# A change to a kernel

A Trainium2 kernel in raw Bass. Each change is traced through the code before it is run; then its result is given, and at the end why.

## The kernel

This version passes the check below. Parts that the changes do not touch are left out, as marked.

~~~python
from contextlib import ExitStack
import concourse.bass as bass
from concourse import mybir
F32 = mybir.dt.float32
BF16 = mybir.dt.bfloat16
I32 = mybir.dt.int32
U32 = mybir.dt.uint32
F32R = mybir.dt.float32r
ALU = mybir.AluOpType
ACT = mybir.ActivationFunctionType
AX = mybir.AxisListType
P = 128
EPS = 1e-5
def network(nc, x, adj, W_w, W_b, a_w, a_b, ln_w, ln_b, F_W, F_b, G_w, G_b,
            R_w, R_b, E_g, E_b, E_W1, E_b1, E_W2, E_b2, out):
    B, N, D = x.shape
    assert N == P and D == P
    TILES = 8
    STREAMS = B // TILES
    ITERS = 30
    STEPS = STREAMS * ITERS
    NE = R_w.shape[1]
# ... lines 23 to 26 left out
    PAIRS = len(COUPLES)
    SLAB = P
    WEIGHT, TOKEN, VAR, MEAN = D, D + 2, D + 3, D + 4
    ROW = D + 5
    EXP_F, EXP_E = D, D + 1
    REGION = SLAB + TOKENS
    EACH = 12
# ... lines 34 to 36 left out
    HELD, RING = 5, 4
# ... lines 38 to 42 left out
    with ExitStack() as ctx:
        def sb(name, shape, dt=F32):
            return ctx.enter_context(nc.sbuf_tensor(name, shape, dt))
        def sem(name):
            return ctx.enter_context(nc.semaphore(name))
        psum = ctx.enter_context(nc.psum_tensor("psum", [P, 8, 512], F32))
# ... lines 49 to 55 left out
        GW, NW = D + 2, D + 2
        psF = ring[0]
        h_parts = [(range(0, 6), banks_of(2, GW)), (range(6, 8), bank_of(2, GW))]
        n_parts = [(range(0, 6), banks_of(5, NW)), (range(6, 8), bank_of(5, NW))]
        psQ, psM = ring[1], ring[2]
        psL = psum[:, 6, 0:TILES * NE].rearrange("p (t e) -> p t e", e=NE)
# ... lines 62 to 65 left out
        resid_all = sb("resid", [P, STREAMS, TILES, D])
        resid = [resid_all[:, s] for s in range(STREAMS)]
        state = [sb(f"state{s}", [P, TILES, ROW]) for s in range(STREAMS)]
        values = [t[:, :, 0:D] for t in state]
        turned_all = sb("turned", [P, 4, TILES, D])
        turned = [turned_all[:, j] for j in range(4)]
        adjT_all = sb("adjT", [P, HELD + RING, TILES, N])
# ... lines 73 to 79 stand in the diff
        shift = [sb(f"shift{j}", [P, 2, TILES]) for j in range(4)]
# ... lines 81 to 87 stand in the diff
        act_tick = sb("act_tick", [P, 1])
        ident = sb("ident", [P, P])
        ones_bf = sb("ones_bf", [P, P], BF16)
        tri = sb("tri", [P, P], BF16)
        wr = sb("wr", [P, NE])
        wr_c = sb("wr_c", [P, NE])
        br_b = sb("br_b", [P, NE])
        descend = sb("descend", [P, NE])
# ... lines 96 to 101 left out
        ids = sb("ids", [P, B], I32)
        logits = [sb(f"logits{j}", [P, TILES, NE]) for j in range(2)]
# ... lines 104 to 131 left out
        def part(t, first, n):
            return t.rearrange("p t d -> p (t d)")[:, first:first + n]
# ... lines 134 to 139 left out
        ones_f = part(prep_a, 6 * P, P)
        w_ffn_plain = part(prep_a, 7 * P, P)
        centred = by_tile(part(prep_b, 0, 2 * P), 2)
        lnb_wide = part(prep_b, 2 * P, P)
        wb_wide = part(prep_b, 3 * P, P)
        cols_in = part(prep_b, 4 * P, 4)
        ab_b = part(prep_b, 4 * P + 4, 1)
        sums = part(prep_b, 4 * P + 8, 4)
# ... lines 148 to 154 stand in the diff
            return adjT_all[:, first:first + n].rearrange("p s t d -> p (s t d)")
        WB = H + D
        w1_all = over_resid(0, 5).rearrange("p (e h) -> p e h", e=NE)
        fold_wide = over_resid(5, 1).rearrange("p (e d) -> p e d", e=NE)
        b1_rows = over_resid(6, 1)[0:NE, 0:H]
        w2_all = over_resid(10, 4).rearrange("p (e c d) -> p e c d", e=NE, c=HC)
# ... lines 161 to 163 left out
        normed = [over_resid(15, 1)[:, D * (4 + j):D * (5 + j)] for j in range(2)]
        y_sum = [over_resid(15, 1)[:, D * (6 + j):D * (7 + j)] for j in range(2)]
# ... lines 166 to 172 stand in the diff
        sorted_rows = nc.dram_tensor("sorted_rows", (PAIRS * REGION + SLAB, ROW), F32, kind="Internal").ap()
        adjT_dram = nc.dram_tensor("adjT_dram", (AWAY, P, TILES * N), F32, kind="Internal").ap()
# ... lines 175 to 178 left out
        prep_v = sem("prep_v")
        prep_t = sem("prep_t")
        x_in = [sem(f"x_in{s}") for s in range(STREAMS)]
# ... lines 182 to 186 left out
        x_stats_done = sem("x_stats_done")
        x_var_ready = sem("x_var_ready")
        x_pow = sem("x_pow")
        x_scaled = sem("x_scaled")
        x_flip = sem("x_flip")
        x_turned = sem("x_turned")
# ... lines 193 to 198 stand in the diff
        x1_stats_done = sem("x1_stats_done")
        x1_var_ready = sem("x1_var_ready")
# ... lines 201 to 216 left out
        x2_var_ready = sem("x2_var_ready")
        x2_pow = sem("x2_pow")
# ... lines 219 to 222 left out
        q_copied = sem("q_copied")
        mix_psum = sem("mix_psum")
# ... lines 225 to 236 stand in the diff
        exps = sem("exps")
        hot_ready = sem("hot_ready")
        rank_psum = sem("rank_psum")
        slots_ready = sem("slots_ready")
        scattered = sem("scattered")
        fold_ready = sem("fold_ready")
# ... lines 243 to 249 stand in the diff
        experts_in = [sem(f"experts_in{j}") for j in range(4)]
        slab_in = [sem(f"slab_in{q}") for q in range(EACH)]
# ... lines 252 to 261 left out
        y_ready = sem("y_ready")
        y_stored = [sem(f"y_stored{q}") for q in range(4)]
# ... lines 264 to 271 stand in the diff
        def halves(v):
            return v.rearrange("p (i h) -> p i h", h=2)
        def of_stats(t, which):
            return t[:, :, :].rearrange("p i (h e) -> p i h e", h=2)[:, :, :, which]
# ... lines 276 to 288 left out
        X_LAG, H_LAG, NUM_LAG, X1_LAG, H0_LAG = 1, 2, 3, 4, 5
# ... lines 290 to 293 left out
        PEELED = PEEL_EACH * (GNN0_SLOTS - PEEL_FROM)
        Q_LAG, MIX_LAG, X3_LAG, ROWS_LAG, ROUTE_LAG, RANK_LAG, PLACE_LAG = 1, 2, 3, 4, 5, 6, 7
# ... lines 296 to 302 stand in the diff
            for lag in lags:
                j = k - lag
# ... lines 305 to 308 left out
        def weights(queue, u):
            e = queue.value_load(slab_exp[0:1, u // 2, u % 2:u % 2 + 1], min_val=0, max_val=NE - 1)
# ... lines 311 to 313 left out
        def _(sp):
            for dst, src in loads:
                sp.dma_start(dst, src).then_inc(weights_in, 16)
            for s in range(STREAMS):
                sp.dma_start(resid[s], xv[s]).then_inc(x_in[s], 16)
                sp.dma_start(values[s], av[s]).then_inc(adj_in[s], 16)
                if s == 0:
                    for dst, src in late_loads:
                        sp.dma_start(dst, src).then_inc(weights_late, 16)
            for j in range(AWAY):
                s = HELD + j
                sp.wait_ge(adjT_ready, s + 1)
                sp.dma_start(adjT_dram[j], adjT[adj_slot(s)].rearrange("p t d -> p (t d)")).then_inc(adj_away[j], 16)
# ... lines 327 to 331 left out
            for j in range(AWAY):
                s = HELD + j
                sp.wait_ge(adj_away[j], 16)
                sp.wait_ge(mix_psum, s - HELD + 1)
                sp.dma_start(adjT[late_slot(s)].rearrange("p t d -> p (t d)"), adjT_dram[j]).then_inc(adj_back[j], 16)
# ... lines 337 to 344 left out
            def load_rows(n):
# ... lines 346 to 348 left out
                at = sp.value_load(slab_row[0:1, n:n + 1], min_val=0, max_val=PAIRS * REGION)
                sp.dma_start(rows_in[n % EACH], sorted_rows[bass.ds(at, SLAB), :]).then_inc(slab_in[n % EACH], 16)
# ... lines 351 to 368 left out
        def _(pool):
# ... lines 370 to 387 left out
            def rsqrt(dst, src, done, n):
                nc.gpsimd.tensor_tensor(dst, src, minus_half[:, 0:src.shape[1]], ALU.pow).then_inc(done, 1)
                pool.wait_ge(done, n + 1)
            for k in range(STREAMS + X1_LAG):
# ... lines 392 to 398 stand in the diff
                                            ).then_inc(x_scaled, 1)
                if d is not None:
# ... lines 401 to 403 left out
                    rsqrt(x1_rstd[d % 4][:, :], x1_var[d % 4][:, :], x1_pow, d)
                    nc.gpsimd.tensor_tensor(halves(shift[d % 4][:, 0, :]), of_stats(x1_stats[d % 4], 1),
                                            halves(x1_rstd[d % 4][:, :]), ALU.mult).then_inc(shift_step, 1)
# ... lines 407 to 409 left out
            def iteration(base):
                for s in range(STREAMS):
                    pool.wait_ge(it_var, base + (s + 1))
                    nc.gpsimd.tensor_tensor(it_rstd[s % 8][:, :], it_vars[s % 4][:, :], minus_half[:, 0:TILES],
                                            ALU.pow).then_inc(it_pow, 1)
                    pool.wait_ge(it_pow, base + (s + 1))
                    nc.gpsimd.tensor_tensor(values[s][:, 0:POOL_TILES, :], values[s][:, 0:POOL_TILES, :],
                                            wide(it_rstd[s % 8][:, 0:POOL_TILES]), ALU.mult).then_inc(it_scaled, 1)
# ... lines 418 to 434 left out
            for low in range(NE - 1):
                n = NE - 1 - low
                nc.gpsimd.iota(pair_code[:, first:first + n], pattern=[[-1, n]], base=16 * (NE - low) + n,
                               channel_multiplier=0, allow_small_or_imprecise_dtypes=True)
                first += n
                last = low == NE - 2
                nc.gpsimd.memset(pair_steps[:, 2, first - 1:first], 0.0 if last else 1.0)
                done = nc.gpsimd.memset(pair_steps[:, 3, first - 1:first], 0.0 if last else float(low + 3 - NE))
# ... lines 443 to 482 stand in the diff
                pool.wait_ge(y_ready, n + 1)
                nc.gpsimd.indirect_dma_start(
# ... lines 485 to 487 left out
            for n in range(6):
                scale(n)
            for n in range(SLABS):
                if n + 6 < SLABS:
                    scale(n + 6)
                store(n)
        @block.vector
        def _(dve):
            chain = [0]
            def link(ins):
# ... lines 498 to 503 stand in the diff
            nc.vector.tensor_scalar(lnb_wide, ones_f, cols_in[:, 2:3], None, ALU.mult)
            link(nc.vector.tensor_tensor(centred[:, 1, :], wl[:, 1, :], lnw_b, ALU.mult))
            nc.vector.tensor_reduce(sums[:, 0:1], wl[:, 0, :], AX.X, ALU.add)
            link(nc.vector.tensor_reduce(sums[:, 1:2], centred[:, 1, :], AX.X, ALU.add))
            link(nc.vector.tensor_scalar(sums[:, 2:4], sums[:, 0:2], -1.0 / D, None, ALU.mult))
            nc.vector.tensor_scalar(centred[:, 0, :], wl[:, 0, :], sums[:, 2:3], None, ALU.add)
            link(nc.vector.tensor_scalar(centred[:, 1, :], centred[:, 1, :], sums[:, 3:4], None, ALU.add))
# ... lines 511 to 513 left out
            nc.vector.tensor_copy(w_gnn0[:, D:GW], ring[1][:, 0, 0:2])
            dve.wait_ge(weights_late, 16 * len(late_loads))
            nc.vector.tensor_copy(crow[:, 0, D:D + 1], ring[1][:, 0, 8:9])
            nc.vector.tensor_tensor(crow[:, 0, D + 1:D + 2], ring[1][:, 0, 9:10], ab_b, ALU.add)
# ... lines 518 to 523 stand in the diff
            link(nc.vector.tensor_tensor(crow[:, 1, 0:D], ring[3][:, 0, :], bias_rows[:, 1, 0:D], ALU.add))
            for piece in range(3):
                link(nc.vector.tensor_copy(cpart[:, piece, :, :], crow))
                if piece < 2:
                    link(nc.vector.tensor_tensor(crow, crow, cpart[:, piece, :, :], ALU.subtract))
            for piece in range(3):
                row = slice(32 * piece, 32 * piece + 1)
                nc.vector.tensor_copy(h_bias[row, :, :],
                                      cpart[row, piece, 0, :].unsqueeze(1).to_broadcast([1, 3, GW]))
                for j in range(2):
                    last = nc.vector.tensor_copy(bias_mv[j][row, :, :],
                                                 cpart[row, piece, 1 + j, 0:D].unsqueeze(1).to_broadcast([1, 4, P]))
            link(last)
            dve.wait_ge(prep_t, 3)
            nc.vector.tensor_copy(params[:, :, 0], ring[1][:, 4, 0:NE])
# ... lines 539 to 555 stand in the diff
                    if n is not None:
                        dve.wait_ge(silu_done, n + 1)
                        statistics(pair_stats[s % 4], values[s]).then_inc(it_stats, 1)
                    if m is not None:
                        dve.wait_ge(it_pow, m + 1)
                        for t in range(POOL_TILES, TILES):
                            last = nc.vector.tensor_scalar(values[r][:, t, :], values[r][:, t, :],
                                                           it_rstd[r % 8][:, t:t + 1], None, ALU.mult)
                        last.then_inc(it_scaled_v, 1)
                    if n is not None:
                        dve.wait_ge(it_stats, n + 1)
                        variance(it_vars[s % 4][:, :], pair_stats[s % 4]).then_inc(it_var, 1)
                    if tail:
                        dve.wait_ge(product, base + (k - STREAMS + 1))
                        nc.vector.tensor_tensor(resid[k], ring[k % 4], resid[k], ALU.add).then_inc(x2_ready, 1)
                        dve.wait_ge(x2_ready, k + 1)
                        statistics(x1_stats[k % 4], resid[k]).then_inc(x2_stats_done, 1)
# ... lines 573 to 579 stand in the diff
                                                       ALU.add).then_inc(state_read, 1)
                    else:
# ... lines 582 to 590 stand in the diff
                    for tiles, view in n_parts:
                        a, z = tiles[0], tiles[-1] + 1
                        if len(tiles) == 6:
                            last = nc.vector.tensor_tensor(
                                st[:, 0, a:z].rearrange("p (b t) -> p b t", b=2), view[:, :, :, D],
                                state[d][:, a:z, EXP_E].rearrange("p (b t) -> p b t", b=2), ALU.mult)
                        else:
                            last = nc.vector.tensor_tensor(st[:, 0, a:z], view[:, :, D], state[d][:, a:z, EXP_E],
# ... lines 599 to 603 left out
                    nc.vector.tensor_tensor(st[:, 2, :], st[:, 1, :], state[d][:, :, EXP_E], ALU.mult
                                            ).then_inc(soft_step, 1)
                    dve.wait_ge(soft_step, 3 * d + 3)
                    for t in range(TILES):
                        num = psum[:, 5 + t // 3, NW * (t % 3):NW * (t % 3) + D]
# ... lines 609 to 629 stand in the diff
                    variance(x1_var[d % 4][:, :], x1_stats[d % 4]).then_inc(x1_var_ready, 1)
# ... lines 631 to 636 left out
            def over_e(v, n=NE):
                return v.unsqueeze(2).to_broadcast([P, TILES, n])
            def over_t(v):
                return v.unsqueeze(1).to_broadcast([P, TILES, v.shape[1]])
            def linker(step_sem, first):
                at = [0]
                def linked(ins):
                    at[0] += 1
                    ins.then_inc(step_sem, 1)
                    dve.wait_ge(step_sem, first + at[0])
                return linked, at
            def finish_rows(s):
                dve.wait_ge(mix_psum, s + 1)
                nc.vector.scalar_tensor_tensor(values[s], psM, 0.0, resid[s], ALU.max, ALU.add).then_inc(x3_ready, 1)
                dve.wait_ge(x3_ready, s + 1)
                if s >= 4:
                    dve.wait_ge(columns_ready, s - 3)
                statistics(x1_stats[s % 4], values[s]).then_inc(x3_stats_done, 1)
            def row_variances(s):
# ... lines 656 to 667 stand in the diff
                    linked(nc.vector.tensor_tensor(cd, lg, over_e(tp[:, k, :]), ALU.is_ge))
                    if k == 1:
                        nc.vector.tensor_tensor(tp[:, 4, :], tp[:, 1, :], tp[:, 0, :], ALU.subtract)
                    linked(nc.vector.tensor_tensor(cd, cd, over_t(descend[:, :]), ALU.mult))
                    linked(nc.vector.tensor_reduce(tp[:, 2 + k, :], cd, AX.X, ALU.max))
                    if k == 0:
                        linked(nc.vector.tensor_tensor(cd, over_t(descend[:, :]), over_e(tp[:, 2, :]), ALU.is_equal))
                        linked(nc.vector.scalar_tensor_tensor(lg, cd, -1e30, lg, ALU.mult, ALU.add))
# ... lines 676 to 679 left out
                if s >= 4:
                    dve.wait_ge(rank_psum, s - 3)
# ... lines 682 to 686 left out
            def find_slots(s):
                ex, nm, pl = parts[s % 4], norms[s % 2], place[:, :, :]
                linked, at = linker(place_step, s * PLACE_STEPS)
                dve.wait_ge(exps, s + 1)
                linked(nc.vector.tensor_tensor(nm[:, 0, :], ex[:, 0, :], ex[:, 1, :], ALU.add))
                linked(nc.vector.reciprocal(nm[:, 1, :], nm[:, 0, :]))
                nc.vector.tensor_tensor(state[s][:, :, WEIGHT:WEIGHT + 2], ex[:, :, :].rearrange("p k t -> p t k"),
                                        nm[:, 1, :].unsqueeze(2).to_broadcast([P, TILES, 2]), ALU.mult)
                dve.wait_ge(rank_psum, s + 1)
                linked(nc.vector.tensor_tensor(pl, psR[:, 0:TILES, :], over_t(pair_end[:, :]), ALU.add))
                linked(nc.vector.tensor_tensor(pair_end[:, :], pair_end[:, :], psR[:, TILES, :], ALU.add))
                linked(nc.vector.tensor_tensor(pl, pl, hot[s % 4][:, :, :], ALU.mult))
                linked(nc.vector.tensor_reduce(rank[:, :], pl, AX.X, ALU.add))
                assert at[0] == PLACE_STEPS
                nc.vector.tensor_copy(slot[:, s, :], rank[:, :]).then_inc(slots_ready, 1)
            def fold_weights(e):
                dve.wait_ge(fold_psum, e + 1)
                nc.vector.scalar_tensor_tensor(w1_all[:, e, 0:H], w1_all[:, e, 0:H], params[:, e, 0:1], psW,
                                               ALU.mult, ALU.add).then_inc(w1_scaled, 1)
# ... lines 706 to 728 stand in the diff
                dve.wait_ge(table_step, table_at[0])
            steps = pair_steps[:, 1, :]
            nc.vector.tensor_scalar(part_of[:, :], slab_j[:, 0:1], 1.0 / P, None, ALU.mult)
            nc.vector.tensor_tensor(pair_steps[:, 4, 0:PAIRS - 1], pair_end[:, 1:PAIRS], pair_end[:, 0:PAIRS - 1],
                                    ALU.subtract)
            table(nc.vector.tensor_tensor(steps, pair_end[:, :], region_0[:, :], ALU.subtract))
            table(nc.vector.tensor_scalar(steps, steps, 1.0 / SLAB, 0.5 - 0.5 / SLAB, ALU.mult, ALU.add))
            table(nc.vector.tensor_scalar(steps, steps, float(1 << 23), None, ALU.add))
# ... lines 737 to 754 left out
            table(nc.vector.scalar_tensor_tensor(slab_from[:, :], slab_is[:, :, 0], float(REGION), slab_from[:, :],
                                                 ALU.mult, ALU.add))
            table(nc.vector.tensor_tensor(slab_last[:, :], slab_from[:, :], slab_last[:, :], ALU.min))
# ... lines 758 to 760 left out
            table(nc.vector.tensor_scalar(slab_has[:, :, 2], slab_is[:, :, 3], float(COUPLES[0][1]), None, ALU.add))
# ... lines 762 to 768 stand in the diff
                nc.vector.tensor_scalar(slab_row[:, own], psT[h][:, 0, :], float(P), None, ALU.mult)
                nc.vector.tensor_scalar(slab_skip[:, own], psT[h][:, 3, :], part_of[:, :], float(FAR),
                                        ALU.is_gt, ALU.mult)
                last = nc.vector.tensor_scalar(slab_exp[:, own, :].rearrange("p j k -> p k j"),
                                               psT[h][:, 1:3, :], float(P), None, ALU.mult)
            last.then_inc(tables_ready, 1)
            def normalize(i, o):
                rows = rows_in[o % EACH]
# ... lines 777 to 783 stand in the diff
                for x in range(2):
                    dve.wait_ge(y_psum, i * (2 * EACH) + (2 * o + x + 1))
                    nc.vector.tensor_tensor(y_sum[x], psY[x], w1_in_use[(2 * o + x) % 8][:, H:WB], ALU.add
# ... lines 787 to 807 left out
        def _(act):
            def iteration(base, peeled=False, tail=False, slots=range(STREAMS)):
                for k in slots:
# ... lines 811 to 814 left out
                    if peeled:
                        if k >= 4:
                            act.wait_ge(state_read, k - 3)
                        nc.scalar.activation(turned[k % 4], values[k], ACT.Tanh).then_inc(tanh_done, 1)
                    elif not tail:
                        act.wait_ge(product, base + (k - STREAMS + 1))
                        nc.scalar.activation(values[k], ring[k % 4], ACT.Tanh).then_inc(tanh_done, 1)
                    if l is not None:
                        act.wait_ge(state_read, l + 1)
                        nc.scalar.activation(values[v], values[v], ACT.Silu).then_inc(silu_done, 1)
# ... lines 825 to 829 left out
            for k in range(GNN0_SLOTS):
                a, e, b, h = in_flight(k, 0, H_LAG, X_LAG, H0_LAG)
                if a is not None:
                    act.wait_ge(adj_psum, a + 1)
                    if a >= HELD + RING:
                        act.wait_ge(adj_away[a - RING - HELD], 16)
                        act.wait_ge(num_psum, a - RING + 1)
                    nc.scalar.copy(adjT[adj_slot(a)], psF).then_inc(adjT_ready, 1)
                if e is not None:
                    act.wait_ge(h_psum, e + 1)
                    for tiles, view in h_parts:
                        a, z = tiles[0], tiles[-1] + 1
                        dst = state[e][:, a:z, EXP_F:EXP_E + 1]
                        if len(tiles) == 6:
                            nc.scalar.activation(dst.rearrange("p (b t) k -> p b t k", b=2), view[:, :, :, D:GW], ACT.Exp)
                        else:
                            nc.scalar.activation(dst, view[:, :, D:GW], ACT.Exp).then_inc(exp_ready, 1)
# ... lines 847 to 852 stand in the diff
                if k >= PEEL_FROM:
                    if k == PEEL_FROM:
                        nc.scalar.activation(act_tick[:, :], minus_half[:, 0:1], ACT.Silu)
# ... lines 856 to 859 left out
            with act.Fori(STREAMS, STEPS, STREAMS) as q:
# ... lines 861 to 867 stand in the diff
                if a is not None:
# ... lines 869 to 872 left out
                if b is not None:
                    act.wait_ge(q_psum, b + 1)
                    nc.scalar.copy(values[b], psQ).then_inc(q_copied, 1)
                if r is not None:
                    act.wait_ge(x3_stats_done, r + 1)
                    nc.scalar.copy(halves(state[r][:, :, MEAN]), of_stats(x1_stats[r % 4], 1)).then_inc(columns_ready, 1)
                if f is not None:
                    act.wait_ge(r_flip, f + 1)
# ... lines 881 to 886 stand in the diff
            for u in range(8):
# ... lines 888 to 893 left out
            def turn(i, o):
                act.wait_ge(slab_flip, i * EACH + (o + 1))
                nc.scalar.activation(turned_T[o % 4], psX[o % 2], ACT.Copy, bias=1.0).then_inc(slab_turned, 1)
# ... lines 897 to 909 left out
        def _(pe):
            pe.wait_ge(consts_ready, 1)
            pe.wait_ge(prep_v, 4)
# ... lines 913 to 919 left out
            pe.wait_ge(prep_v, 5)
# ... lines 921 to 927 stand in the diff
                return last
            def rows(dst, terms, bias=None):
                for bank in range(2):
                    if bias is not None:
                        nc.tensor.matmul(dst[:, 4 * bank:4 * bank + 4, :], ones_bf[:, :], bias_mv[bias][:, :, :],
# ... lines 933 to 939 left out
            for k in range(STREAMS + NUM_LAG):
                a, e, b, d = in_flight(k, 0, H_LAG, X_LAG, NUM_LAG)
                if a is not None:
# ... lines 943 to 946 left out
                        pe.wait_ge(x_turned, a - 1)
# ... lines 948 to 955 stand in the diff
                            n = min(3, TILES - t)
                            nc.tensor.matmul(dst[:, 0:n, :], ones_bf[:, :], h_bias[:, 0:n, :], start=True, stop=False,
                                             skip_group_check=True)
                        last = nc.tensor.matmul(dst[:, t % 3, :], turned[e % 4][:, t, :], w_gnn0[:, :], start=False,
                                                stop=True, skip_group_check=True)
                    last.then_inc(h_psum, 1)
                if b is not None:
                    pe.wait_ge(adjT_ready, min(k + 1, STREAMS))
                    pe.wait_ge(x_scaled, b + 1)
# ... lines 965 to 970 stand in the diff
                        last = nc.tensor.matmul(psum[:, 5 + t // 3, NW * (t % 3):NW * (t % 3) + D + 1],
                                                adjT[adj_slot(d)][:, t, :], state[d][:, t, 0:D + 1], start=True,
                                                stop=True, skip_group_check=True)
                    last.then_inc(num_psum, 1)
            def iteration(base, peeled=False, tail=False):
                for k in range(STREAMS):
                    (n, s), (m, r) = stages([FLIP_LAG, EVAC_LAG], k, base, peeled, tail)
                    if n is not None:
# ... lines 979 to 984 left out
                        flip(ring[s % 4], values[s]).then_inc(it_flip, 1)
# ... lines 986 to 994 left out
            def fold_sums(e):
                if e == 0:
                    pe.wait_ge(fold_ready, 2)
                    pe.wait_ge(experts_in[0], 16)
                else:
                    pe.wait_ge(w1_scaled, e)
                nc.tensor.matmul(psW, fold_wide[:, e, :], w1_all[:, e, 0:H], start=True, stop=False)
                nc.tensor.matmul(psW, ident[0:NE, e:e + 1].to_broadcast([NE, P]), b1_rows, start=False, stop=True
                                 ).then_inc(fold_psum, 1)
            for k in range(GNN1_SLOTS):
                a, b, f, d, h = in_flight(k, 0, Q_LAG, ROWS_LAG, MIX_LAG, RANK_LAG)
                if a is not None:
# ... lines 1007 to 1011 left out
                    else:
                        pe.wait_ge(r_turned, a - ROWS_LAG)
                    flip(psF, values[a]).then_inc(x2_flip, 1)
                if b is not None:
# ... lines 1016 to 1020 left out
                    rows(psQ, [(lambda t: turned[b % 3][:, t, :], lambda t: w_mix[:, 1, :])]).then_inc(q_psum, 1)
                if f is not None:
# ... lines 1023 to 1026 left out
                    flip(psF, values[f]).then_inc(r_flip, 1)
                if d is not None:
# ... lines 1029 to 1033 left out
                    if d < HELD or d >= HELD + AWAY:
                        mask = adjT[adj_slot(d)]
                    else:
                        pe.wait_ge(adj_back[d - HELD], 16)
# ... lines 1038 to 1043 stand in the diff
                        pe.wait_ge(x2_ready, STREAMS)
                    else:
                        pe.wait_ge(route_step, ROUTE_STEPS * (f - 1) + 1)
                    if k > RANK_LAG:
                        pe.wait_ge(place_step, (k - RANK_LAG - 1) * PLACE_STEPS + 4)
                    for t in range(TILES):
                        last = nc.tensor.matmul(psL[:, t, :], turned[3][:, t, :], wr_c[:, :], start=True, stop=True)
                    last.then_inc(logit_psum, 1)
                if h is not None:
                    pe.wait_ge(hot_ready, h + 1)
                    if h >= 1:
                        pe.wait_ge(place_step, (h - 1) * PLACE_STEPS + 4)
                    pe.wait_ge(route_step, ROUTE_STEPS * min(k - ROUTE_LAG, STREAMS - 1) + 1)
                    picks = hot[h % 4][:, :, :]
                    nc.tensor.matmul(psR[:, 0:TILES, :], tri[:, :], picks, start=True, stop=False, skip_group_check=True)
                    for t in range(TILES):
                        rest = TILES - t
                        last = nc.tensor.matmul(psR[:, t + 1:TILES + 1, :], ones_bf[:, :],
# ... lines 1062 to 1070 stand in the diff
            pe.wait_ge(tables_ready, 1)
            def expert_of(i, o):
                at = slab_exp[0:1, bass.ds(i * EACH + o // 2, 1), o % 2:o % 2 + 1].rearrange("p j k -> p (j k)")
                return pe.value_load(at, min_val=0, max_val=NE - 1)
            def turn(i, o):
                pe.wait_ge(rows_normed, i * EACH + (o + 1))
                nc.tensor.transpose(psX[o % 2], normed[o % 2], ident[:, :]).then_inc(slab_flip, 1)
# ... lines 1078 to 1106 left out
            pe.wait_ge(experts_in[1], 16 * NE)
# ... lines 1108 to 1135 left out
~~~

## The check

Each version is built for the chip and then run in the instruction-level simulator with its race detector on. The run must end, and the outputs must be finite and agree with the reference within bounds. A version can fail by a data race, a semaphore race, a deadlock, NaN or inf, wrong values, a read of memory that it has not written, or a refusal by the build. The simulator fills memory that was never written with NaN and refuses most reads of bytes that still belong to an earlier tile.

## Change 1, to the kernel above

~~~diff
--- before.py
+++ after.py
@@ -73,7 +73,8 @@
         adjT = [adjT_all[:, j] for j in range(HELD + RING)]
         pair_stats = [sb(f"pair_stats{j}", [P, TILES // 2, 6]) for j in range(4)]
         x1_stats = [sb(f"x1_stats{j}", [P, TILES // 2, 6]) for j in range(4)]
-        x_var = [sb(f"x_var{j}", [P, TILES]) for j in range(4)]
+        x_vars = sb("x_vars", [P, STREAMS, TILES])
+        x_var = [x_vars[:, j] for j in range(STREAMS)]
         x_rstd = [sb(f"x_rstd{j}", [P, TILES]) for j in range(4)]
         x1_var = [sb(f"x1_var{j}", [P, TILES]) for j in range(4)]
         x1_rstd = [sb(f"x1_rstd{j}", [P, TILES]) for j in range(4)]
@@ -81,7 +82,8 @@
         it_vars = [sb(f"it_vars{j}", [P, TILES]) for j in range(4)]
         it_rstd = [sb(f"it_rstd{j}", [P, TILES]) for j in range(8)]
         row_vars = [sb(f"row_vars{j}", [P, TILES]) for j in range(4)]
-        row_rstd = [sb(f"row_rstd{j}", [P, TILES]) for j in range(4)]
+        row_rstds = sb("row_rstds", [P, 4, 4, TILES])
+        row_log, row_guess, row_work, row_rstd = [[row_rstds[:, i, j] for j in range(4)] for i in range(4)]
         soft = [sb(f"soft{j}", [P, 3, TILES]) for j in range(2)]
         minus_half = sb("minus_half", [P, TILES])
         minus_one = sb("minus_one", [P, TILES])
@@ -148,7 +150,7 @@
         params_rows = part(prep_b, 5 * P, P)[0:2 * NE, :]
         bias_rows = by_tile(part(prep_c, 0, 3 * GW), 3)
         crow = by_tile(part(prep_c, 3 * GW, 3 * GW), 3)
-        cpart = sb("cpart", [P, 3, 3, GW], BF16)
+        cpart = part(adjT[HELD + 3], 0, 9 * GW // 2).bitcast(BF16).rearrange("p (a b d) -> p a b d", a=3, b=3)
         def over_resid(first, n):
             return resid_all[:, first:first + n].rearrange("p s t d -> p (s t d)")
         def over_adjT(first, n):
@@ -166,7 +168,8 @@
         w1_in_use = [over_adjT(0, 5)[:, WB * q:WB * (q + 1)] for q in range(8)]
         hidden = [by_tile(over_adjT(5, 2)[:, H * j:H * (j + 1)], HC) for j in range(4)]
         rows_in = [over_adjT(7, 2)[:, ROW * q:ROW * (q + 1)] for q in range(EACH)]
-        row_scale = [sb(f"row_scale{j}", [P, 1]) for j in range(EACH)]
+        row_scales = sb("row_scales", [P, EACH])
+        row_scale = [row_scales[:, j:j + 1] for j in range(EACH)]
         psX = [psum[:, j, 0:SLAB] for j in range(2)]
         psH = [by_tile(psum[:, 2 + j, :], HC) for j in range(4)]
         psY = [psum[:, 6 + j, 0:D] for j in range(2)]
@@ -193,6 +196,7 @@
         h_psum = sem("h_psum")
         exp_ready = sem("exp_ready")
         src_ready = sem("src_ready")
+        src_ready_a = sem("src_ready_a")
         num_psum = sem("num_psum")
         soft_step = sem("soft_step")
         x1_ready = sem("x1_ready")
@@ -225,12 +229,13 @@
         x3_ready = sem("x3_ready")
         x3_stats_done = sem("x3_stats_done")
         x3_var_ready = sem("x3_var_ready")
-        x3_pow = sem("x3_pow")
+        x3_root = sem("x3_root")
         columns_ready = sem("columns_ready")
         r_flip = sem("r_flip")
         r_turned = sem("r_turned")
         logit_psum = sem("logit_psum")
         route_step = sem("route_step")
+        root_step = sem("root_step")
         place_step = sem("place_step")
         pair_tables = sem("pair_tables")
         centred_logits = sem("centred_logits")
@@ -243,7 +248,6 @@
         fold_psum = sem("fold_psum")
         w1_scaled = sem("w1_scaled")
         table_step = sem("table_step")
-        diag_ready = sem("diag_ready")
         table_psum = sem("table_psum")
         tables_ready = sem("tables_ready")
         pads_in = sem("pads_in")
@@ -264,8 +268,9 @@
         xv = x.rearrange("(s t) n d -> s n t d", s=STREAMS)
         av = adj.rearrange("(s t) n d -> s n t d", s=STREAMS)
         out_rows = out.rearrange("b n d -> (b n) d")
-        ROUTE_STEPS, PLACE_STEPS = 15, 6
+        ROUTE_STEPS, ROOT_STEPS, PLACE_STEPS = 15, 4, 6
         prep_ready = [0]
+        table_at = [0]
         block = ctx.enter_context(nc.Block())
         def wide(v, n=D):
             return v.unsqueeze(2).to_broadcast([P, v.shape[1], n])
@@ -296,7 +301,7 @@
         GNN1_SLOTS = STREAMS + PLACE_LAG
         def not_first(i):
             return not isinstance(i, int) or i > 0
-        FOLD_FROM = STREAMS - 5
+        FOLD_FROM = STREAMS - 3
         def in_flight(k, *lags):
             return [k - lag if 0 <= k - lag < STREAMS else None for lag in lags]
         def stages(lags, k, base, peeled, tail):
@@ -392,7 +397,7 @@
                 c, d = in_flight(k, 0, X1_LAG)
                 if c is not None:
                     pool.wait_ge(x_var_ready, c + 1)
-                    rsqrt(x_rstd[c % 4][:, :], x_var[c % 4][:, :], x_pow, c)
+                    rsqrt(x_rstd[c % 4][:, :], x_var[c], x_pow, c)
                     pool.wait_ge(x_in[c], 16)
                     pool.wait_ge(adj_psum, c + 1)
                     nc.gpsimd.tensor_tensor(values[c], resid[c], wide(x_rstd[c % 4][:, :]), ALU.mult
@@ -443,40 +448,27 @@
             done.then_inc(pair_tables, 1)
             for s in range(STREAMS):
                 pool.wait_ge(x2_var_ready, s + 1)
-                rsqrt(x_rstd[s % 4][:, :], x_var[s % 4][:, :], x2_pow, s)
+                rsqrt(x_rstd[s % 4][:, :], x_var[s % 4], x2_pow, s)
+                nc.gpsimd.tensor_copy(state[s][:, :, TOKEN].bitcast(I32), ids[:, s * TILES:(s + 1) * TILES])
                 nc.gpsimd.tensor_tensor(values[s], resid[s], wide(x_rstd[s % 4][:, :]), ALU.mult
                                         ).then_inc(x2_scaled, 1)
-                nc.gpsimd.tensor_copy(state[s][:, :, TOKEN].bitcast(I32), ids[:, s * TILES:(s + 1) * TILES])
             def scatter(s, tiles):
                 for t in tiles:
                     nc.gpsimd.indirect_dma_start(
                         out=sorted_rows, in_=state[s][:, t, :], in_offset=None,
                         out_offset=bass.IndirectOffsetOnAxis(ap=slot[:, s, t:t + 1].bitcast(U32), axis=0),
                     ).then_inc(scattered, 16)
-            SCATTER_LAG = PLACE_LAG - X3_LAG
-            for k in range(STREAMS + SCATTER_LAG):
-                s, m = in_flight(k, 0, SCATTER_LAG)
-                if m is not None:
-                    pool.wait_ge(x3_pow, m + 1)
-                    pool.wait_ge(columns_ready, m + 1)
-                    pool.wait_ge(slots_ready, m + 1)
-                    scatter(m, range(TILES // 2))
-                if s is not None:
-                    c = s % 4
-                    if s >= 4:
-                        pool.wait_ge(route_step, ROUTE_STEPS * (s - 4) + 1)
-                    pool.wait_ge(x3_var_ready, s + 1)
-                    nc.gpsimd.tensor_tensor(row_rstd[c][:, :], row_vars[c][:, :], minus_half[:, :], ALU.pow
-                                            ).then_inc(x3_pow, 1)
-                if m is not None:
-                    scatter(m, range(TILES // 2, TILES))
+            for m in range(STREAMS):
+                pool.wait_ge(columns_ready, m + 1)
+                pool.wait_ge(slots_ready, m + 1)
+                scatter(m, range(TILES))
             def scale(n):
                 if n >= EACH:
                     pool.wait_ge(rows_normed, n - EACH + 1)
                 pool.wait_ge(slab_in[n % EACH], 16 * (n // EACH + 1))
                 nc.gpsimd.tensor_tensor(store_at[n % EACH][:, :], rows_in[n % EACH][:, TOKEN:TOKEN + 1].bitcast(I32),
                                         slab_skip[:, n:n + 1], ALU.add).then_inc(store_known, 1)
-                nc.gpsimd.tensor_tensor(row_scale[n % EACH][:, :], rows_in[n % EACH][:, VAR:VAR + 1], minus_half[:, 0:1],
+                nc.gpsimd.tensor_tensor(row_scale[n % EACH], rows_in[n % EACH][:, VAR:VAR + 1], minus_half[:, 0:1],
                                         ALU.pow).then_inc(scale_pow, 1)
             def store(n):
                 pool.wait_ge(store_known, n + 1)
@@ -498,6 +490,17 @@
                 chain[0] += 1
                 ins.then_inc(prep_v, 1)
                 dve.wait_ge(prep_v, chain[0])
+            def statistics(dst, src):
+                for i in range(TILES // 2):
+                    last = nc.vector.bn_stats(dst[:, i, :], src[:, 2 * i:2 * i + 2, :].rearrange("p t d -> p d t"))
+                return last
+            def variance(dst, src, scale=1.0 / D, offset=EPS):
+                return nc.vector.tensor_scalar(halves(dst), of_stats(src, 2), scale, offset, ALU.mult, ALU.add)
+            def x_statistics(c):
+                dve.wait_ge(x_in[c], 16)
+                statistics(pair_stats[c % 4], resid[c]).then_inc(x_stats_done, 1)
+                dve.wait_ge(x_stats_done, c + 1)
+                variance(x_var[c], pair_stats[c % 4]).then_inc(x_var_ready, 1)
             dve.wait_ge(weights_in, 16 * len(loads))
             dve.wait_ge(consts_ready, 1)
             nc.vector.tensor_scalar(wb_wide, ones_f, cols_in[:, 3:4], None, ALU.mult)
@@ -518,6 +521,7 @@
             nc.vector.tensor_tensor(w_mix[:, :, :], wl[:, 2:4, :], ring[2][:, 0:2, :], ALU.subtract)
             nc.vector.memset(crow[:, 1:3, D:GW], 0.0)
             link(nc.vector.tensor_copy(w_ffn_plain, ring[0][:, 2, :]))
+            x_statistics(0)
             dve.wait_ge(prep_t, 2)
             nc.vector.tensor_tensor(wr_c[:, :], wr[:, :], ring[2][:, 4, 0:NE], ALU.subtract)
             link(nc.vector.tensor_copy(crow[:, :, 0:D], bias_rows[:, :, 0:D]))
@@ -539,17 +543,6 @@
             link(nc.vector.tensor_copy(params[:, :, 1], ring[1][:, 4, NE:2 * NE]))
             link(nc.vector.tensor_tensor(fold[:, :], params[:, :, 1], params[:, :, 0], ALU.subtract))
             prep_ready[0] = chain[0]
-            def statistics(dst, src):
-                for i in range(TILES // 2):
-                    last = nc.vector.bn_stats(dst[:, i, :], src[:, 2 * i:2 * i + 2, :].rearrange("p t d -> p d t"))
-                return last
-            def variance(dst, src, scale=1.0 / D, offset=EPS):
-                return nc.vector.tensor_scalar(halves(dst), of_stats(src, 2), scale, offset, ALU.mult, ALU.add)
-            def x_statistics(c):
-                dve.wait_ge(x_in[c], 16)
-                statistics(pair_stats[c % 4], resid[c]).then_inc(x_stats_done, 1)
-                dve.wait_ge(x_stats_done, c + 1)
-                variance(x_var[c % 4][:, :], pair_stats[c % 4]).then_inc(x_var_ready, 1)
             def iteration(base, peeled=False, tail=False, slots=range(STREAMS)):
                 for k in slots:
                     (n, s), (m, r) = stages([STATS_LAG, SCALE_LAG], k, base, peeled, tail)
@@ -573,7 +566,7 @@
                         dve.wait_ge(x2_stats_done, k + 1)
                         if k >= 4:
                             dve.wait_ge(x2_pow, k - 3)
-                        variance(x_var[k % 4][:, :], x1_stats[k % 4]).then_inc(x2_var_ready, 1)
+                        variance(x_var[k % 4], x1_stats[k % 4]).then_inc(x2_var_ready, 1)
                     elif peeled:
                         dve.wait_ge(tanh_done, base + (k + 1))
                         nc.vector.scalar_tensor_tensor(values[k], turned[k % 4], 0.01, values[k], ALU.mult,
@@ -582,9 +575,8 @@
                         dve.wait_ge(tanh_done, base + (k + 1))
                         nc.vector.scalar_tensor_tensor(values[k], values[k], 0.01, ring[k % 4], ALU.mult,
                                                        ALU.add).then_inc(state_read, 1)
-            x_statistics(0)
             for k in range(GNN0_SLOTS):
-                d, e, c = in_flight(k, X1_LAG, H_LAG, -1)
+                d, e = in_flight(k, X1_LAG, H_LAG)
                 if d is not None:
                     st = soft[d % 2]
                     dve.wait_ge(num_psum, d + 1)
@@ -609,21 +601,19 @@
                         last = nc.vector.scalar_tensor_tensor(resid[d][:, t, :], num, st[:, 2, t:t + 1],
                                                               resid[d][:, t, :], ALU.mult, ALU.add)
                     last.then_inc(x1_ready, 1)
+                if k == H_LAG:
+                    x_statistics(H_LAG + 2)
                 if e is not None:
                     dve.wait_ge(exp_ready, e + 1)
-                    for tiles, view in h_parts:
-                        a, z = tiles[0], tiles[-1] + 1
-                        if len(tiles) == 6:
-                            for b in range(2):
-                                nc.vector.tensor_tensor(values[e][:, 3 * b:3 * b + 3, :], view[:, b, :, 0:D],
-                                                        wide(state[e][:, 3 * b:3 * b + 3, EXP_F]), ALU.mult)
-                        else:
-                            nc.vector.tensor_tensor(values[e][:, a:z, :], view[:, :, 0:D],
-                                                    wide(state[e][:, a:z, EXP_F]), ALU.mult).then_inc(src_ready, 1)
+                    view = h_parts[0][1]
+                    for b in range(2):
+                        last = nc.vector.tensor_tensor(values[e][:, 3 * b:3 * b + 3, :], view[:, b, :, 0:D],
+                                                       wide(state[e][:, 3 * b:3 * b + 3, EXP_F]), ALU.mult)
+                    last.then_inc(src_ready, 1)
                 if d is not None:
                     dve.wait_ge(x1_ready, d + 1)
                     statistics(x1_stats[d % 4], resid[d]).then_inc(x1_stats_done, 1)
-                if c is not None:
+                for c in ([1], [2, 3])[k] if k < H_LAG else [k + 3] if k + 3 < STREAMS else []:
                     x_statistics(c)
                 if d is not None:
                     dve.wait_ge(x1_stats_done, d + 1)
@@ -656,12 +646,24 @@
                 dve.wait_ge(x3_stats_done, s + 1)
                 variance(state[s][:, :, VAR], x1_stats[s % 4], (1.0 + EPS) / D, EPS * EPS)
                 variance(row_vars[s % 4][:, :], x1_stats[s % 4]).then_inc(x3_var_ready, 1)
+            def rows_roots(s):
+                linked, at = linker(root_step, s * ROOT_STEPS)
+                guess, w = row_guess[s % 4], row_work[s % 4]
+                dve.wait_ge(x3_root, 2 * s + 2)
+                linked(nc.vector.tensor_tensor(w, guess, guess, ALU.mult))
+                linked(nc.vector.tensor_tensor(w, w, row_vars[s % 4][:, :], ALU.mult))
+                linked(nc.vector.tensor_scalar(w, w, -0.5, 1.5, ALU.mult, ALU.add))
+                linked(nc.vector.tensor_tensor(row_rstd[s % 4], guess, w, ALU.mult))
+                assert at[0] == ROOT_STEPS
+            def scale_logits(s):
+                dve.wait_ge(logit_psum, s + 1)
+                nc.vector.tensor_tensor(logits[s % 2][:, :, :], psL, over_e(row_rstd[s % 4]), ALU.mult
+                                        ).then_inc(route_step, 1)
             def route(s):
                 lg, cd, tp, ex = logits[s % 2][:, :, :], cand[:, :, :], tops[s % 4], parts[s % 4]
                 linked, at = linker(route_step, s * ROUTE_STEPS)
-                dve.wait_ge(x3_pow, s + 1)
-                dve.wait_ge(logit_psum, s + 1)
-                linked(nc.vector.tensor_tensor(lg, psL, over_e(row_rstd[s % 4][:, :]), ALU.mult))
+                at[0] = 1
+                dve.wait_ge(route_step, s * ROUTE_STEPS + 1)
                 linked(nc.vector.tensor_tensor(lg, lg, over_t(br_b[:, :]), ALU.add))
                 for k in range(2):
                     linked(nc.vector.tensor_reduce(tp[:, k, :], lg, AX.X, ALU.max))
@@ -706,23 +708,26 @@
             dve.wait_ge(pair_tables, 1)
             nc.vector.tensor_copy(pair_end[:, :], region_0[:, :])
             for k in range(GNN1_SLOTS):
-                c, f, a = in_flight(k, PLACE_LAG, X3_LAG, ROUTE_LAG)
-                if 0 <= k - FOLD_FROM - 1 < NE:
-                    fold_weights(k - FOLD_FROM - 1)
-                if c is not None:
-                    find_slots(c)
+                c, f, a, n = in_flight(k, PLACE_LAG, X3_LAG, ROUTE_LAG, X3_LAG + 1)
+                if a is not None:
+                    scale_logits(a)
                 if f is not None:
                     finish_rows(f)
                     row_variances(f)
+                if c is not None:
+                    find_slots(c)
                 if a is not None:
                     route(a)
+                if n is not None:
+                    rows_roots(n)
                 if k == 9:
                     nc.vector.tensor_scalar(fold_wide, fold[:, :].unsqueeze(2).to_broadcast([P, NE, D]), 1.0 / D, None,
                                             ALU.mult).then_inc(fold_ready, 1)
                 if k == FOLD_FROM - 1:
                     dve.wait_ge(experts_in[3], 16)
                     nc.vector.tensor_scalar(b1_rows, b1_rows, 1.0 / D, None, ALU.mult).then_inc(fold_ready, 1)
-            table_at = [0]
+                if 0 <= k - FOLD_FROM < NE:
+                    fold_weights(k - FOLD_FROM)
             def table(ins):
                 table_at[0] += 1
                 ins.then_inc(table_step, 1)
@@ -762,7 +767,7 @@
             for h in range(2):
                 last = nc.vector.tensor_tensor(diag[h], ident[:, 0:HALF[h]].unsqueeze(1).to_broadcast([P, 4, HALF[h]]),
                                                slab_has[:, h, :].unsqueeze(2).to_broadcast([P, 4, HALF[h]]), ALU.mult)
-            last.then_inc(diag_ready, 1)
+            table(last)
             dve.wait_ge(table_psum, 1)
             for h in range(2):
                 own = slice(h * P, h * P + HALF[h])
@@ -777,7 +782,7 @@
                 if o >= 2 or not_first(i):
                     dve.wait_ge(slab_flip, i * EACH + (o - 1))
                 dve.wait_ge(scale_pow, i * EACH + (o + 1))
-                nc.vector.tensor_scalar(normed[o % 2], rows[:, 0:D], rows[:, MEAN:MEAN + 1], row_scale[o % EACH][:, :],
+                nc.vector.tensor_scalar(normed[o % 2], rows[:, 0:D], rows[:, MEAN:MEAN + 1], row_scale[o % EACH],
                                         ALU.subtract, ALU.mult).then_inc(rows_normed, 1)
             def finish(i, o, again=True):
                 rows, out_at = rows_in[o % EACH], y_out[o % 4]
@@ -847,6 +852,13 @@
                 if b is not None:
                     act.wait_ge(x_flip, b + 1)
                     nc.scalar.copy(turned[b % 4], psF).then_inc(x_turned, 1)
+                if e is not None:
+                    act.wait_ge(exp_ready, e + 1)
+                    tiles, view = h_parts[1]
+                    for t in tiles:
+                        last = nc.scalar.activation(values[e][:, t, :], view[:, t - tiles[0], 0:D], ACT.Copy,
+                                                    scale=state[e][:, t, EXP_F:EXP_F + 1])
+                    last.then_inc(src_ready_a, 1)
                 if h is not None:
                     act.wait_ge(shift_step, 2 * h + 2)
                     first_states(h).then_inc(h0_ready, 1)
@@ -861,7 +873,7 @@
                 iteration(q)
             iteration(STEPS, tail=True, slots=range(EVAC_LAG))
             for k in range(GNN1_SLOTS):
-                a, b, f, e, r = in_flight(k, 0, Q_LAG, ROWS_LAG, ROUTE_LAG + 1, X3_LAG + 1)
+                a, b, f, e, r, v = in_flight(k, 0, Q_LAG, ROWS_LAG, ROUTE_LAG + 1, X3_LAG + 1, X3_LAG)
                 if e is not None:
                     act.wait_ge(centred_logits, e + 1)
                     nc.scalar.activation(parts[e % 4][:, :, :], parts[e % 4][:, :, :], ACT.Exp).then_inc(exps, 1)
@@ -881,6 +893,13 @@
                     if f >= 1:
                         act.wait_ge(logit_psum, f)
                     nc.scalar.copy(turned[3], psF).then_inc(r_turned, 1)
+                if v is not None:
+                    act.wait_ge(x3_var_ready, v + 1)
+                    if v >= 4:
+                        act.wait_ge(root_step, ROOT_STEPS * (v - 3))
+                    nc.scalar.activation(row_log[v % 4], row_vars[v % 4][:, :], ACT.Ln).then_inc(x3_root, 1)
+                    act.wait_ge(x3_root, 2 * v + 1)
+                    nc.scalar.activation(row_guess[v % 4], row_log[v % 4], ACT.Exp, scale=-0.5).then_inc(x3_root, 1)
             act.wait_ge(tables_ready, 1)
             act.wait_ge(w1_scaled, NE)
             act.wait_ge(experts_in[2], 16)
@@ -921,7 +940,6 @@
             nc.tensor.matmul(ring[2][:, 4, 0:NE], mean_mat, wr[:, :], start=True, stop=True)
             nc.tensor.matmul(ring[3][:, 0, :], lnb_wide, w_ffn_plain, start=True, stop=True).then_inc(prep_t, 1)
             nc.tensor.transpose(ring[1][:, 4, 0:2 * NE], params_rows, ident[0:2 * NE, 0:2 * NE]).then_inc(prep_t, 1)
-            pe.wait_ge(prep_v, prep_ready[0])
             def flip(dst, src):
                 for t in range(TILES):
                     last = nc.tensor.transpose(dst[:, t, :], src[:, t, :], ident[:, :])
@@ -948,8 +966,11 @@
                     flip(psF, values[a]).then_inc(adj_psum, 1)
                 if e is not None:
                     pe.wait_ge(x_turned, e + 1)
-                    if e >= 1:
+                    if e == 0:
+                        pe.wait_ge(prep_v, prep_ready[0])
+                    else:
                         pe.wait_ge(src_ready, e)
+                        pe.wait_ge(src_ready_a, e)
                     for t in range(TILES):
                         dst = psum[:, 2 + t // 3, 0:3 * GW].rearrange("p (t d) -> p t d", d=GW)
                         if t % 3 == 0:
@@ -965,6 +986,7 @@
                     flip(psF, values[b]).then_inc(x_flip, 1)
                 if d is not None:
                     pe.wait_ge(src_ready, d + 1)
+                    pe.wait_ge(src_ready_a, d + 1)
                     if d >= 1:
                         pe.wait_ge(x1_ready, d)
                     for t in range(TILES):
@@ -1038,6 +1060,8 @@
                         mask = adjT[late_slot(d)]
                     rows(psM, [(lambda t: turned[d % 3][:, t, :], lambda t: w_mix[:, 0, :]),
                                (lambda t: mask[:, t, :], lambda t: values[d][:, t, :])], bias=1).then_inc(mix_psum, 1)
+                if 0 <= k - FOLD_FROM < NE:
+                    fold_sums(k - FOLD_FROM)
                 if f is not None:
                     pe.wait_ge(r_turned, f + 1)
                     if f == 0:
@@ -1062,9 +1086,7 @@
                                                 picks[:, t, :].unsqueeze(1).to_broadcast([P, rest, PAIRS]),
                                                 start=False, stop=t == TILES - 1, skip_group_check=True)
                     last.then_inc(rank_psum, 1)
-                if 0 <= k - FOLD_FROM < NE:
-                    fold_sums(k - FOLD_FROM)
-            pe.wait_ge(diag_ready, 1)
+            pe.wait_ge(table_step, table_at[0])
             for h in range(2):
                 last = nc.tensor.matmul(psT[h], frac[:, :], diag[h], start=True, stop=True)
             last.then_inc(table_psum, 1)
~~~

### Trace

1. Hunks in order:
- `x_vars` gives 16 variance slots instead of 4.
- `row_rstds` holds log, guess, work and rstd, 4 copies each.
- `cpart` moves into adjT slot 8.
- `row_scales` becomes one tensor.
- Semaphores: `src_ready_a` and `root_step` are new, `x3_root` replaces `x3_pow`, `diag_ready` goes.
- `table_at` is hoisted and `FOLD_FROM` goes from STREAMS-5 to STREAMS-3.
- Pool: `x_var` indices change, the TOKEN copy moves before the `x2_scaled` multiply, the row pow is removed, and scatter runs in one plain loop.
- DVE: `x_statistics(0)` runs inside the preparation with a new order of c, and only tiles 0-5 of the source are written.
- DVE routing: `rows_roots` and `scale_logits` are new, the slot body is reordered, and the folds move to its end.
- ACT: it writes source tiles 6-7, and runs Ln and Exp for the root.
- PE: the preparation wait moves to e == 0, there are extra `src_ready_a` waits, `fold_sums` moves earlier, and the diag wait uses `table_step`.

2. `cpart`: 9*130/2 = 585 fp32 words fit the 1024 of one adjT slot, and the bitcast gives 1170 = 3*3*130 bf16. Who else writes slot 8? The HELD+RING ring has 9 slots, and its last is first needed by a late stream. That ACT copy needs a PE flip issued after `pe.wait_ge(prep_v, prep_ready[0])` at k=2. DVE has read `cpart` by then, so this closes on that wait.

3. The moved preparation wait: PE at k=0 and 1 writes only `psF` = ring[0]. The visible late preparation reads use ring[1], ring[2] and ring[3]. The read `ring[0][:, 2, :]` into `w_ffn_plain` is followed by `link`. PE uses `w_ffn_plain` as a matmul operand after `pe.wait_ge(prep_v, 5)`, so that read precedes the flips. The h matmuls into banks 2-4 come after the moved wait. The placement of `prep_a`, `prep_b` and `prep_c` is in left-out lines, and nothing printed shows an overlap.

4. Order of c: 0 in the preparation, k=0 gives 1, k=1 gives 2 and 3, and k=2 gives 4 (`x_statistics(H_LAG + 2)`) then 5. k=3 gives 6 and k=12 gives 15. Every c appears once and ascending, so `x_stats_done` = c+1 and `x_var_ready` = c+1 hold. `x_var[c]` has its own slot. The reuse at x2 waits `x2_pow` from k=4.

5. Source split: DVE reads banks 2 and 3, ACT reads bank 4 at `view[:, t - 6, 0:D]`. The scale column EXP_F is written by ACT's exp and covered by `act.wait_ge(exp_ready, e + 1)`. Could PE overwrite bank 4 early? The next h group waits `src_ready` e and `src_ready_a` e. The num matmul waits both at d+1. The flip that read `values[e]` precedes `h_psum` through `x_turned`. A `[P,1]` scale on an ACTIVATE is a legal pointer operand, as the Trainium skill states on ScalarE. Closed.

6. Root chain: ACT raises `x3_root` to 2v+1 with Ln, waits for it, then to 2v+2 with Exp. DVE `rows_roots(s)` waits 2s+2. For v=4 ACT waits `root_step` 4, which is stream 0 finished, so `row_guess[0]` is free. `row_vars[0]` is rewritten for s=4 at k=7, while `rows_roots(0)` ran at k=4 after Ln had read. `row_rstd[a%4]` is made at k=a+4 and read at k=a+5 after its link wait. `scale_logits` supplies step 1 and `at[0] = 1` keeps the 15 count. Closed.

7. Scatter: TOKEN precedes the multiply that raises `x2_scaled`. PE's flip depends on that, and the chain runs on to `slots_ready`. VAR and WEIGHT are DVE writes before `slots_ready`, and MEAN is under `columns_ready`. This replaces the ordering that the `x3_pow` wait gave.

8. Folds: k=13..20 gives e=0..7. `fold_ready` reaches 2 at k=12, and `fold_sums(e)` waits `w1_scaled` e from DVE's previous slot. No cycle appears. `table(last)` is the last table step, and PE is traced after DVE, so `table_at[0]` is final.

9. DVE slot order. Before: `find_slots(k-7)`, then `finish_rows(k-3)`, then `route(k-5)`, whose first op read psL. After: `scale_logits(k-5)` reads psL first. Which accesses relied on the old order? psL is in bank 6. The declaration of psR is left out, but PE guards the two as one bank. Before logits it waits `place_step, (k - RANK_LAG - 1) * PLACE_STEPS + 4`, which is the end of the psR reads. Before rank matmuls it waits `route_step ... + 1`, which is a psL read finished. The other ranges agree: psF banks 0-1, psQ 2-3, psM 4-5. psW is a wide fold result that overlaps the ranks in time with no mutual wait, which points to bank 7.

10. Middle trip, PE k=10: logits f=6 go to psL, raising `logit_psum` to 7, then the ranks h=4 go to psR. The rank waits are `hot_ready` 5, `place_step` 3*6+4=22 and `route_step` 15*5+1=76. The value 76 means stream 5's logits were scaled. It says nothing of stream 6. DVE k=11 now begins with `scale_logits(6)`, which waits only `logit_psum` 7.

11. Does anything else hold DVE until `rank_psum` 5? At k=10 DVE ends with `route(5)`, which waits `rank_psum` 2, and `rows_roots(6)`, which waits `x3_root` 14 from ACT. Neither depends on h=4. Before the change `find_slots(4)` waited `rank_psum` 5 ahead of the psL read, and that was the ordering edge. Now DVE may read bank 6 while PE writes the ranks in it.

12. Last trip: PE k=19 writes logits 15 and then ranks 13, whose wait is 15*14+1=211. DVE k=20 starts `scale_logits(15)` on `logit_psum` 16 while rank 13 may run. Only at k=20 does PE wait for 226. The same gap recurs each slot from k=6. The columns are disjoint, but the Trainium skill's PSUM page says a TensorE write and a VectorE access on one bank and quadrant collide whatever the address.

13. The other places close on printed waits. The remaining one is the bank 6 read moved ahead of `find_slots`: the edge is gone, with psR's bank inferred from the mutual waits. The likely failure is an unordered PSUM bank access between PE's rank matmuls and DVE's `scale_logits`.

Verdict before the run: it fails with a data race (chance of passing: 36 in 100).

### Result

The version failed with a data race.

~~~text
PsumBankConflict: PSUM bank conflict (core 0): DVE READ(psum) and the earlier PE WRITE(psum) both use PSUM bank 6, partitions 0-31, and nothing orders them: the earlier instruction is PE instruction #9460 and engine DVE is only synchronized with PE instructions through #9451.
Prior Instruction I-16047 :  PE Matmult out=[dt.float32@psum_set+3552:[[4096, 128], [1, 28]]] in=[dt.bfloat16@hot0_set+196:[[224, 128], [1, 28]], dt.bfloat16@ones_bf_set:[[128, 128], [1, 128]]] start_tensor_calc=False stop_tensor_calc=True tile_size=(128, 128) tile_position=(0, 0)  update:S[rank_psum]++1
Current Instruction I-11284 : DVE TensorTensor wait:S[logit_psum]>=3 out=[dt.float32@logits0_set:[[64, 128], [1, 64]]] in=[dt.float32@psum_set+3072:[[4096, 128], [1, 64]], dt.float32@row_rstds_set+112:[[128, 128], [1, 8], [0, 8]]] op=AluOpType.mult  update:S[route_step]++1
~~~

## Trying a fix

Step 11 found this: DVE's `logit_psum` >= 3 read of stream 2 meets PE #9460, the last rank matmul of `hot0`, stream 0. Synchronization reaches only #9451, nine matmuls earlier. `scale_logits(s)` must wait for rank s-2; waiting there keeps the early scaling.

~~~diff
--- before.py
+++ after.py
@@ -658,4 +658,6 @@
             def scale_logits(s):
                 dve.wait_ge(logit_psum, s + 1)
+                if s >= 2:
+                    dve.wait_ge(rank_psum, s - 1)
                 nc.vector.tensor_tensor(logits[s % 2][:, :, :], psL, over_e(row_rstd[s % 4]), ALU.mult
                                         ).then_inc(route_step, 1)
~~~

Rank s-2 then ends before the bank 6 read, and rank s-1 already waits for that read through `route_step`. The new risk is a deadlock, but rank s-2 needs only `hot_ready`, `place_step` and `route_step` values that DVE raises in earlier slots, so no cycle forms. The run stopped early in the routing loop, so a later fault in the folds or scatter could still show; the traced waits make that unlikely. Chance of passing: 88 in 100.

The patched version passed the check.

The run confirms that the wait in `scale_logits` cures the fault without a deadlock; the patched version was not run on a chip. The bank needs the wait, and `find_slots(s - 2)` asks for the same `rank_psum` count later in that DVE slot. But `finish_rows` and `row_variances`, which stand between the two and need no ranks, now wait for them too, as they did before the change. Given up is the overlap of scaling with those ranks. Placing `scale_logits(a)` with this wait after `row_variances(f)` would free those two calls of it. The change's other hunks were not tested alone.

## Why change 1 failed

The PSUM page of the Trainium skill decides the case: a TensorE write and a VectorE read in one bank and 32-partition quadrant must be ordered, even at disjoint columns. Before the change `find_slots(s - 2)`, with its `rank_psum` wait, stood ahead of the psL read in `route(s)`. On a chip the two would do harm when they overlap: the page reports `PSUM_COLLISION` and mostly wrong data in colliding reads.

The trace in hindsight. Steps 9 to 11 decided it, and they hold. The counts recompute: at PE slot 10 the rank waits are 5, 22 and 76, and at slot 19 the last is 211. Step 12's "from k=6" is the slot of the reported ranks.

Step 9 inferred the bank of psR, whose declaration is left out; the address 3552 in the message settles it as bank 6. Its bank 7 for psW remains a guess, and its banks for psF, psQ and psM rest on the left-out declaration of `ring`. Steps 1, 4, 8 and 12 assume 16 streams, though B is not printed; `over_resid(15, 1)` requires at least 16. Step 2's user of adjT slot 8 and step 3's preparation buffers rest on left-out lines; the run of the patched version raises no objection there.

To carry over. When an engine's PSUM access is moved ahead of another call on the same queue, list the semaphore waits in that call and check whether one of them ordered the access against another engine's accesses in the same bank and quadrant, whatever their addresses.
